# A change to a kernel

A Trainium2 kernel in raw Bass. Each change is traced through the code before it is run; then its result is given, and at the end why.

## The inputs

From the reference program:

~~~python
kernel_name = 'mk_conv_seq_d2_conv_nhwc256_r2_77eefb'
~~~

The reference program's inputs, by name, type and shape:

~~~text
x: float32 [2, 128, 128, 128]
L0_conv_n1_g: float32 [128]
L0_conv_n1_b: float32 [128]
L0_conv_n2_g: float32 [128]
L0_conv_n2_b: float32 [128]
L0_conv_w1: float32 [2, 8, 16, 16]
L0_conv_b1: float32 [2, 8, 16]
L0_conv_w2: float32 [2, 8, 16, 16]
L0_conv_b2: float32 [2, 8, 16]
L0_conv_mw1: float32 [128, 512]
L0_conv_mb1: float32 [512]
L0_conv_mw2: float32 [512, 128]
L0_conv_mb2: float32 [128]
L1_conv_n1_g: float32 [128]
L1_conv_n1_b: float32 [128]
L1_conv_n2_g: float32 [128]
L1_conv_n2_b: float32 [128]
L1_conv_w1: float32 [2, 8, 16, 16]
L1_conv_b1: float32 [2, 8, 16]
L1_conv_w2: float32 [2, 8, 16, 16]
L1_conv_b2: float32 [2, 8, 16]
L1_conv_mw1: float32 [128, 512]
L1_conv_mb1: float32 [512]
L1_conv_mw2: float32 [512, 128]
L1_conv_mb2: float32 [128]
~~~

## The kernel

This version passes the check below. Parts that the changes do not touch are left out, as marked.

~~~python
from contextlib import ExitStack
import numpy as np
import concourse.bass as bass
from concourse import mybir
F32 = mybir.dt.float32
F32R = mybir.dt.float32r
I32 = mybir.dt.int32
ALU = mybir.AluOpType
ACT = mybir.ActivationFunctionType
P = 128
IMAGES, LAYERS = 2, 2
H = W = C = 128
HALF = C // 2
BLOCK = 16
BLOCKS = HALF // BLOCK
LATENT = 4 * C
CHUNKS = LATENT // P
KWS = W // 2
ROWS = 4
TILES = H // ROWS
TOK = ROWS * W
GROUP = 4
CGROUPS = C // GROUP
BATCHES = KWS // GROUP
UNITS = 2 * BATCHES + 2
LN_EPS = 1e-5
LAM = 0.01
DC = float(np.sqrt(H * W))
MAGIC = float(0x5F3759DF - 2 ** 22 - 2 ** 30)
STEPS = [(layer, image) for layer in range(LAYERS) for image in range(IMAGES)]
LAG = 2
PAIRS = TILES // 2
RS = PAIRS + LAG
BATCH = (2, 4, 4, 5, 5, 5, 5, 2)
PRO_POOL = (1, 2, 2, 2, 2, 2, 2, 0)
PRO_ACT = (1, 2, 2, 3, 3, 3, 2, 1)
CHAIN = 12
MASKS = 3 * BLOCKS
CONSTS = 7 * P + MASKS
EVEN = KWS + 1
PB = 8
R_DVE = 20
EARLY = 13
SOON = 24
V_DVE = SOON // 2 + 2
V_ACT = CGROUPS - V_DVE
R_POOL0 = TILES - R_DVE
ROW0_BATCH = 4
Z_DVE0 = TILES - sum(PRO_ACT) - sum(PRO_POOL)
SPEC_IN = 16 * 6
RAW_IN = MLP_IN = 16 * 2
X_CREDIT = 2
def row_of():
    h = np.arange(P)
    h[:HALF], h[HALF] = np.arange(1, HALF + 1), 0
    return h
# ... lines 57 to 59 left out
    turn = 2 * np.pi / P
# ... lines 61 to 80 left out
class Chain:
    def __init__(self, eng, sem):
        self.eng, self.sem, self.base, self.trip, self.n = eng, sem, 0, None, 0
    def add(self, ins):
        ins.then_inc(self.sem, 1)
        self.n += 1
    def settle(self):
        at = self.base + self.n
        self.eng.wait_ge(self.sem, at if self.trip is None else self.trip * self.per + at)
    def enter(self, trip, per, first):
        self.base, self.n, self.trip, self.per = self.base + self.n - first * per, 0, trip, per
    def leave(self, end):
        assert self.n == self.per, self.n
        self.base, self.n, self.trip = self.base + end * self.per, 0, None
def afno(nc, x, consts, params, out):
    ctx = ExitStack()
    with ctx:
        top = [(nc.sbuf_base + 63) // 64 * 64]
        def at(name, shape, offset, dtype=F32):
            return nc.alloc_sbuf_tensor_at(name, shape, dtype, offset=offset)
        def size(shape):
            return int(np.prod(shape[1:])) * 4
        def sb(name, shape, dtype=F32):
            offset = top[0]
            top[0] = (offset + size(shape) + 31) // 32 * 32
            return at(name, shape, offset, dtype)
        def sem(name):
            return ctx.enter_context(nc.semaphore(name))
# ... lines 109 to 120 left out
        def rows_of(s):
            return paired[s % 2]
        def spec_of(s):
            return spectra[(s + 1) % 2]
        def y_of(s):
            return columns_of[s % 2]
        def v_of(s):
            return paired[(s + 1) % 2]
        def resid_of(s):
            return arena[s % 2]
        cst = sb("cst", [P, CONSTS])
        FW, FH, IH, DE, DO, IDENT, REVERSE = (cst[:, i * P:(i + 1) * P] for i in range(7))
# ... lines 133 to 145 left out
        stats = sb("stats", [P, 2, 4 * ROWS, 3])
        rstd = sb("rstd", [P, 2, 4 * ROWS])
# ... lines 148 to 164 left out
        xnext = at("xnext", [P, 4, ROWS, C], o); o += size(xnext.shape)
        gz = at("gz", [P, 4, ROWS, C], o); o += size(gz.shape)
        hn = at("hn", [P, 2, ROWS, C], o); o += size(hn.shape)
        hth = at("hth", [P, 2, TOK], o, F32R); o += size(hth.shape)
        htl = at("htl", [P, 2, TOK], o, F32R); o += size(htl.shape)
        gel = at("gel", [P, 2, CHUNKS, TOK], o); o += size(gel.shape)
        mw1h = at("mw1h", [P, LATENT], o, F32R); o += size(mw1h.shape)
        mw1l = at("mw1l", [P, LATENT], o, F32R); o += size(mw1l.shape)
        mw2 = at("mw2", [P, CHUNKS, C], o); o += size(mw2.shape)
        mb2rep = at("mb2rep", [P, C], o); o += size(mb2rep.shape)
        shift = at("shift", [P, 2, 4 * ROWS], o); o += size(shift.shape)
        assert o <= work_end
        o = arena_at[1]
        pst = at("pst", [P, TILES * ROWS, 3], o); o += size(pst.shape)
        prs = at("prs", [P, TILES * ROWS], o); o += size(prs.shape)
        pnm = at("pnm", [P, TILES * ROWS], o); o += size(pnm.shape)
        pva = at("pva", [P, PB * ROWS], o); o += size(pva.shape)
        pn0 = at("pn0", [P, PB * ROWS], o); o += size(pn0.shape)
        ps = ctx.enter_context(nc.psum_tensor("ps", [P, 8, 512], F32))
        between = nc.dram_tensor("between", [IMAGES, H, W, C], F32).ap()
        aside = nc.dram_tensor("aside", [IMAGES, TILES, W, ROWS, C], F32).ap()
# ... lines 186 to 189 left out
        st_pro, z_dve, z_act, z_pool, gz_done, r_done, r_dve = (
            sem(n) for n in ("st_pro", "z_dve", "z_act", "z_pool", "gz_done", "r_done", "r_dve"))
# ... lines 192 to 196 left out
        ih_mm, v_act, v_dve = sem("ih_mm"), sem("v_act"), sem("v_dve")
        mlp_w, mlp_b_mm, mlp_b = sem("mlp_w"), sem("mlp_b_mm"), sem("mlp_b")
        iw_mm, h2_done, rs_done = sem("iw_mm"), sem("h2_done"), sem("rs_done")
        iw_soon = sem("iw_soon")
        hn_done, t_mm, hi_out, lo_out = sem("hn_done"), sem("t_mm"), sem("hi_out"), sem("lo_out")
        f1_mm, gelu_out, f2_mm, x_out, mb2_done, z_new = (
            sem("f1_mm"), sem("gelu_out"), sem("f2_mm"), sem("x_out"), sem("mb2_done"), sem("z_new"))
        xn_in = [sem(f"xn_in{i}") for i in range(4)]
        x_st = [sem(f"x_st{i}") for i in range(2)]
        row0_in, row0_st = sem("row0_in"), sem("row0_st")
        early_st, late_st = sem("early_st"), sem("late_st")
        gz_st = [sem(f"gz_st{i}") for i in range(4)]
        resid_in = [sem(f"resid_in{i}") for i in range(3)]
        dve_own, pool_own = sem("dve_own"), sem("pool_own")
        source = [x[0], x[1], between[0], between[1]]
        target = [between[0], between[1], out[0], out[1]]
        def tile_of(j, r):
            t = 2 * j + r // 2
            return t * -1 + (TILES - 1) if r % 2 else t
        def rows(dram, h0, n):
            return dram[bass.ds(h0, n), :, :].rearrange("h w c -> w h c")
        def transfers(sp, dram, tile, j, r, done, row0, store):
            last = isinstance(j, int) and 4 * j + r == TILES - 1
            h0 = tile_of(j, r) * ROWS + (1 if r % 2 == 0 or last else 0)
            whole = [(rows(dram, h0, ROWS - last), tile[:, 1:] if last else tile, done)]
            if last:
                whole.append((rows(dram, 0, 1), tile[:, 0:1], row0))
            for far, near, signal in whole:
                sp.dma_start(far if store else near, near if store else far).then_inc(signal, 16)
        block = ctx.enter_context(nc.Block())
        def inverse_std(dve, chain, m2, v, y, t):
            chain.add(dve.tensor_scalar(v, m2, -0.5 / C, -0.5 * LN_EPS, ALU.mult, ALU.add))
            chain.settle()
            chain.add(dve.tensor_scalar(y.bitcast(I32), v.bitcast(I32), -0.5, MAGIC, ALU.mult, ALU.add))
            for _ in range(3):
                chain.settle()
                chain.add(dve.tensor_tensor(t, y, y, ALU.mult))
                chain.settle()
                chain.add(dve.tensor_tensor(t, t, v, ALU.mult))
                chain.settle()
                chain.add(dve.scalar_tensor_tensor(y, t, 1.5, y, ALU.add, ALU.mult))
            chain.settle()
        def spectrum_of(n):
            return n if isinstance(n, int) and n < 2 else n - 2
        def place(c):
            return c % HALF, c // HALF
        def evict_a(copy, s, q, cg, r):
            dst = spec_of(s)[:, :, q, :, bass.ds(GROUP * cg, GROUP)]
            return copy(dst, ps[:, 2 + r].rearrange("p (i k r) -> p k r i", i=GROUP, r=2))
        def pairs(row):
            return row.rearrange("p (t e) -> p t e", e=2)
        def zrow(s, h):
            return rows_of(s)[:, :, bass.ds(h, 1), :].rearrange("p t h e -> p t (h e)")
        RESID_IN = (16 * 4, 16 * 4, 16 * (TILES - 8))
        def by_row(tile):
            return tile.rearrange("p h (t e) -> p h t e", e=2)
        def ztile(s, h0):
            return rows_of(s)[:, :, bass.ds(h0, ROWS), :].rearrange("p t h e -> p h t e")
        def gains(g):
            return pairs(g).unsqueeze(1).to_broadcast([P, ROWS, C // 2, 2])
        def evict_v(copy, s, cg, r):
            n = GROUP // 2
            return copy(v_of(s)[:, bass.ds(n * cg, n), :, :], ps[:, r].rearrange("p (t e h) -> p t h e", t=n, e=2))
        @block.sync
        def _(sp):
            def load_spectral(layer):
                p = params[layer]
                sp.dma_start(wraw[0:HALF], p["blocks"][0:HALF]).then_inc(spec_in, 16)
                for j in range(2):
                    sp.dma_start(wraw[HALF:, :, j], p["blocks"][HALF:, :, 1 - j]).then_inc(spec_in, 16)
                sp.dma_start(vectors[:, 0:3, :], p["vectors"]).then_inc(spec_in, 16)
                b2 = p["b2"].unsqueeze(0).to_broadcast([P, 2, 2, HALF])
                sp.dma_start(b2rep[:, :, :, :], b2).then_inc(spec_in, 16)
                sp.dma_start(betarow[0:1, :], p["n1_b"]).then_inc(spec_in, 16)
            def load_gain(layer):
                sp.dma_start(gain1[:, :], params[layer]["n1_g"].to_broadcast([P, C])).then_inc(gain_in, 16)
            def load_raw(layer):
                sp.dma_start(mw1raw[:, :], params[layer]["mw1"]).then_inc(raw_in, 16)
                sp.dma_start(columns[:, :], params[layer]["columns"]).then_inc(raw_in, 16)
            def load_mlp(layer):
                p = params[layer]
                sp.dma_start(mw2[:, :, :], p["mw2"].rearrange("(m k) c -> k m c", m=CHUNKS)).then_inc(mlp_in, 16)
                sp.dma_start(mb2rep[:, :], p["mb2"].to_broadcast([P, C])).then_inc(mlp_in, 16)
            def load_first(b, a, n, h):
                sp.dma_start(first[:, a:a + n, :], rows(source[0], h, n)).then_inc(x_in[b], 16)
            at_row = [ROWS * sum(BATCH[:b]) for b in range(len(BATCH) + 1)]
            for b in range(len(BATCH)):
                lo, hi = at_row[b], at_row[b + 1]
                if lo <= HALF < hi:
                    load_first(b, lo, HALF - lo, lo + 1)
                    sp.dma_start(first[:, HALF, :], source[0][0]).then_inc(row0_in, 16)
                    load_first(b, HALF + 1, hi - HALF - 1, HALF + 1)
                else:
                    load_first(b, lo, hi - lo, lo + (lo < HALF))
            def slot_of(t):
                return 2 * t if t < TILES // 2 else 2 * (TILES - 1 - t) + 1
            turns = sorted(range(TILES), key=lambda t: 2 * t + 1 if t < R_POOL0 else t - R_POOL0)
            for t in turns:
                if t < R_POOL0:
                    sp.wait_ge(r_done, t + 1)
                else:
                    sp.wait_ge(r_dve, t - R_POOL0 + 1)
                sp.dma_start(aside[0, slot_of(t)], first[:, ROWS * t:ROWS * t + ROWS, :]).then_inc(
                    early_st if t < EARLY else late_st, 16)
            def put_aside(s, j, r):
                sp.wait_ge(r_done, R_POOL0 + TILES * s + 4 * j + r + 1)
                to = aside[(s + 1) % 2, bass.ds(4 * j + r, 1)].rearrange("t w h c -> w (t h) c")
                sp.dma_start(to, gz[:, r]).then_inc(gz_st[r], 16)
            for s, (layer, _) in enumerate(STEPS):
                last = s == len(STEPS) - 1
                if s:
                    for i in range(2):
                        sp.wait_ge(x_st[i], 16 * (TILES // 2) * s)
                    sp.wait_ge(row0_st, 16 * s)
                    for r in range(4):
                        sp.wait_ge(gz_st[r], 16 * (TILES // 4) * s)
# ... lines 313 to 315 left out
                load_raw(layer)
                sp.wait_ge(y_done, (UNITS + 1) * (s + 1))
                load_mlp(layer)
                if not last and STEPS[s + 1][0] != layer:
                    load_gain(layer + 1)
                    load_spectral(layer + 1)
                def load(j, r):
                    sp.wait_ge(r_done, R_POOL0 + TILES * s + 4 * j + r - 3)
                    transfers(sp, source[s + 1], xnext[:, r], j, r, xn_in[r], row0_in, False)
                def store(j, r):
                    sp.wait_ge(x_out, X_CREDIT + TILES * s + 4 * j + r + 1)
                    transfers(sp, target[s], xout[:, r % 2], j, r, x_st[r % 2], row0_st, True)
                if not last:
                    for r in range(4):
                        load(0, r)
                for n in range(TILES):
                    sp.wait_ge(ih_mm, CGROUPS * s + n + 1)
                    sp.dma_start(resid_of(s)[:, ROWS * n:ROWS * n + ROWS, :], aside[s % 2, n]).then_inc(
                        resid_in[min(n // 4, 2)], 16)
                if not last:
                    with sp.Fori(1, TILES // 4 - 1) as j:
                        for r in range(4):
                            store(j - 1, r)
                            load(j, r)
                            put_aside(s, j - 1, r)
                    for r in range(4):
                        store(TILES // 4 - 2, r)
                        load(TILES // 4 - 1, r)
                        put_aside(s, TILES // 4 - 2, r)
                    for r in range(4):
                        store(TILES // 4 - 1, r)
                    for r in range(4):
                        put_aside(s, TILES // 4 - 1, r)
                else:
                    with sp.Fori(0, TILES // 4 - 1) as j:
                        for r in range(4):
                            store(j, r)
                    for r in range(4):
                        store(TILES // 4 - 1, r)
            for i in range(2):
                sp.wait_ge(x_st[i], 16 * (TILES // 2) * len(STEPS))
            sp.wait_ge(row0_st, 16 * len(STEPS))
        @block.tensor
        def _(pe):
            def dc_bias(n):
                pe.wait_ge(spec_built, n + 1)
                if n:
                    pe.wait_ge(h2_done, TILES * IMAGES * n)
                for q in range(2):
                    mm = pe.matmul(ps[:, 7, q:q + 1], w1s[0:HALF, 0, q].rearrange("p r c -> p (r c)"),
                                   beta64[0:HALF, q:q + 1], start=(q == 0), stop=True, skip_group_check=True)
                mm.then_inc(dc_mm, 1)
            def evicted(s, cg):
                if s == 0:
                    pe.wait_ge(a_act, cg + 1)
                elif cg % 2:
                    pe.wait_ge(a_dve, CGROUPS // 2 * (s - 1) + cg // 2 + 1)
                else:
                    pe.wait_ge(a_act, CGROUPS + CGROUPS // 2 * (s - 1) + cg // 2 + 1)
            def dft_w(s):
                if s:
                    pe.wait_ge(z_new, TILES * s)
                else:
                    pe.wait_ge(z_dve, Z_DVE0)
                    pe.wait_ge(z_act, sum(PRO_ACT))
                    pe.wait_ge(z_pool, sum(PRO_POOL))
                for cg in range(CGROUPS):
                    if cg >= 4:
                        evicted(s, cg - 4)
                    for i in range(GROUP):
                        mm = pe.matmul(ps[:, 2 + cg % 4, P * i:P * i + P], rows_of(s)[:, (GROUP * cg + i) // 2, :, i % 2], FW,
                                       start=True, stop=True)
                    mm.then_inc(s1_mm, 1)
            def dft_h(s, n):
                g, q = spectrum_of(n), n % 2
                b = g // 2
                if g >= 2:
                    pe.wait_ge(g_out, 2 * BATCHES * s + g - 1)
                for i in range(GROUP):
                    mm = pe.matmul(ps[:, q, P * i:P * i + P],
                                   spec_of(s)[:, GROUP * b + i, q].rearrange("p r c -> p (r c)"), FH,
                                   start=True, stop=True)
                mm.then_inc(s2_mm, 1)
# ... lines 399 to 405 left out
                def both(dst, src, w_even, w_odd, start):
                    pe.matmul(dst[:, :, 0:EVEN], w_even, src[:, :, 0:EVEN], start=start, stop=True,
                              skip_group_check=True)
                    return pe.matmul(dst[:, :, EVEN:], w_odd, src[:, :, EVEN:], start=False, stop=True,
                                     skip_group_check=True)
# ... lines 411 to 425 left out
            def mix2(s, n):
                q, kws = n % 2, 1 if n in (2, 3) else GROUP
                pe.wait_ge(o_out, UNITS * s + n + 1)
                if n >= 2:
                    pe.wait_ge(v_out, UNITS * s + n - 1)
                for i in range(kws):
                    mm = pe.matmul(ps[:, 4 + q, P * i:P * i + P], osb[:, q, i, :],
                                   w2s[:, q].rearrange("p r c -> p (r c)"), start=True, stop=True)
                mm.then_inc(m2_mm, 1)
# ... lines 435 to 452 left out
            def edges(s):
                pe.wait_ge(t_edge, s + 1)
                for i, m in enumerate((REVERSE, IDENT)):
                    mm = pe.matmul(ps[:, 6, 0:2 * C], m, tedge[:, i].rearrange("p k c -> p (k c)"),
                                   start=(i == 0), stop=(i == 1))
                mm.then_inc(x_mm, 1)
            def turned(s, cg):
                if cg > SOON + 3:
                    pe.wait_ge(v_act, V_ACT * s + cg // 2 + 1 + (cg - SOON - 3) // 2)
                elif cg % 2:
                    pe.wait_ge(v_dve, V_DVE * s + cg // 2 + 1)
                else:
                    pe.wait_ge(v_act, V_ACT * s + cg // 2 + 1)
            def first_pair(s, a, b):
                if a == 0:
                    pe.wait_ge(h2_done, TILES * s)
                for cg in (b - 2, b - 1):
                    turned(s, cg)
                t = slice(GROUP // 2 * a, GROUP // 2 * b)
                for bank, m, h0 in ((6, DE, 0), (7, DO, H - ROWS)):
                    dst = ps[:, bank - (2 if a else 0), 0:ROWS * GROUP * (b - a)]
                    mm = pe.matmul(dst, m, v_of(s)[:, t, h0:h0 + ROWS, :], start=True, stop=True)
                mm.then_inc(iw_soon if a == 0 else iw_mm, 1)
# ... lines 476 to 489 left out
            def mlp_bias(s):
                pe.wait_ge(raw_in, RAW_IN * (s + 1))
                for m in range(CHUNKS):
                    mm = pe.matmul(ps[:, 0, m:m + 1], mw1raw[:, P * m:P * m + P], beta2[:, 0:1],
                                   start=(m == 0), stop=(m == CHUNKS - 1), skip_group_check=True)
                mm.then_inc(mlp_b_mm, 1)
            def idft_w(s, p):
                pe.wait_ge(h2_done, TILES * s + 2 * p)
                even = v_of(s)[:, :, bass.ds(p * ROWS, ROWS), :]
                odd = v_of(s)[:, :, bass.ds(p * -ROWS + (H - ROWS), ROWS), :]
                pe.matmul(ps[:, 6], DE, even, start=True, stop=True)
                if isinstance(p, int) and p == PAIRS - 1:
                    dst = ps[:, 7].rearrange("p (t h e) -> p t h e", h=ROWS, e=2)
                    pe.matmul(dst[:, :, 1:], DO, odd[:, :, 1:], start=True, stop=True, skip_group_check=True)
                    mm = pe.matmul(dst[:, :, 0], DE, odd[:, :, 0], start=False, stop=True, skip_group_check=True)
                else:
                    mm = pe.matmul(ps[:, 7], DO, odd, start=True, stop=True)
                mm.then_inc(iw_mm, 1)
            def turn(s, n, r):
                pe.wait_ge(hn_done, TILES * s + n + 1)
                if not (isinstance(n, int) and n < 2):
                    pe.wait_ge(lo_out, TILES * s + n - 1)
                for i in range(ROWS):
                    mm = pe.transpose(ps[:, 4 + r % 2, P * i:P * i + P], hn[:, r % 2, i, :], IDENT)
                mm.then_inc(t_mm, 1)
            def fc1(s, n, r, m):
                if m == 0:
                    pe.wait_ge(lo_out, TILES * s + n + 1)
                if not (isinstance(n, int) and n == 0 and m < 2):
                    pe.wait_ge(gelu_out, CHUNKS * TILES * s + CHUNKS * n + m - 1)
                h, l = mw1h[:, P * m:P * m + P], mw1l[:, P * m:P * m + P]
                bank = ps[:, 2 + m % 2]
                pe.matmul(bank, h, hth[:, r % 2, :], start=True, stop=False)
                pe.matmul(bank, h, htl[:, r % 2, :], start=False, stop=False)
                pe.matmul(bank, l, hth[:, r % 2, :], start=False, stop=True).then_inc(f1_mm, 1)
            def fc2(s, n, r, m):
                pe.wait_ge(gelu_out, CHUNKS * TILES * s + CHUNKS * n + m + 1)
                if m == 0:
                    pe.wait_ge(x_out, X_CREDIT + TILES * s + n - 1)
                for i in range(ROWS):
                    mm = pe.matmul(ps[:, r % 2, P * i:P * i + P], gel[:, r % 2, m, P * i:P * i + P], mw2[:, m, :],
                                   start=(m == 0 and i == 0), stop=(m == CHUNKS - 1), skip_group_check=True)
                if m == CHUNKS - 1:
                    mm.then_inc(f2_mm, 1)
            def keep_warm(n):
                for _ in range(n):
                    pe.matmul(ps[:, 2, 0:P], IDENT, FH, start=True, stop=True)
            def mlp(s):
                turned(s, SOON + 3)
                first_pair(s, SOON, CGROUPS)
                mlp_bias(s)
                idft_w(s, 1)
                keep_warm(14)
                turn(s, 0, 0)
                keep_warm(5)
                pe.wait_ge(mlp_w, s + 1)
                for m in range(CHUNKS):
                    fc1(s, 0, 0, m)
                    if m == 1:
                        pe.wait_ge(mlp_b, s + 1)
                        turn(s, 1, 1)
                pe.wait_ge(mlp_in, MLP_IN * (s + 1))
                def tile(j, r):
                    n = 4 * j + r
                    known = n if isinstance(j, int) else 4
                    for m in range(CHUNKS):
                        if known + 1 < TILES:
                            fc1(s, n + 1, r + 1, m)
                        fc2(s, n, r, m)
                        if m == 0 and r % 2 == 0 and known + 4 < TILES:
                            idft_w(s, 2 * j + r // 2 + 2)
                        if m == 1 and known + 2 < TILES:
                            turn(s, n + 2, r + 2)
# ... lines 563 to 576 left out
        def _(act):
            def a_out(s, q, j, r):
                act.wait_ge(s1_mm, CGROUPS * s + CGROUPS // 2 * q + 4 * j + r + 1)
                evict_a(act.copy, s, q, 4 * j + r, r).then_inc(a_act, 1)
            def g_copy(s, n, q, first=False):
                act.wait_ge(s2_mm, 2 * BATCHES * s + spectrum_of(n) + 1)
                if first:
                    act.copy(nyq[HALF:P, q], ps[HALF:P, q, 0:P])
                else:
                    act.wait_ge(m1_mm, UNITS * s + n - 1)
                act.copy(gsb[:, q].rearrange("p j k -> p (j k)"), ps[:, q]).then_inc(g_out, 1)
            def e_copy(s, n, q, kws=GROUP):
                act.wait_ge(m1_mm, UNITS * s + n + 1)
                src = ps[:, 2 + q].rearrange("p (j k) -> p j k", j=GROUP)
                act.copy(usb[:, q, 0:kws, 0:EVEN], src[:, 0:kws, 0:EVEN]).then_inc(e_out, 1)
            def o_relu(s, n, q, kws=GROUP, first=False):
                act.wait_ge(u_out, UNITS * s + n + 1)
                if not first:
                    act.wait_ge(m2_mm, UNITS * s + n - 1)
                dst = osb[:, q, 0:kws, :].rearrange("p j k -> p (j k)")
                src = usb[:, q, 0:kws, :].rearrange("p j k -> p (j k)")
                act.activation(dst, src, ACT.Relu, bias=b1v[:, q:q + 1]).then_inc(o_out, 1)
            def v_out_(s, cg, r):
                act.wait_ge(ih_mm, CGROUPS * s + cg + 1)
                evict_v(act.copy, s, cg, r).then_inc(v_act, 1)
            def normal(s, j, r, part):
                n = 4 * j + r
                if part == 0:
                    act.wait_ge(rs_done, RS * s + 2 * j + r // 2 + 1)
                    if not (isinstance(j, int) and n < 2):
                        act.wait_ge(t_mm, TILES * s + n - 1)
# ... lines 608 to 612 left out
                if part:
                    ins.then_inc(hn_done, 1)
            def hi(s, n, r):
                act.wait_ge(t_mm, TILES * s + n + 1)
                act.copy(hth[:, r % 2, :], ps[:, 4 + r % 2]).then_inc(hi_out, 1)
            def gelu(s, n, r, m):
                act.wait_ge(f1_mm, CHUNKS * TILES * s + CHUNKS * n + m + 1)
                if m == 0 and not (isinstance(n, int) and n < 2):
                    act.wait_ge(f2_mm, TILES * s + n - 1)
                act.activation(gel[:, r % 2, m, :], ps[:, 2 + m % 2], ACT.Gelu, bias=mb1f[:, m:m + 1]).then_inc(
                    gelu_out, 1)
# ... lines 624 to 642 left out
            for s in range(len(STEPS)):
# ... lines 644 to 652 left out
                else:
                    act.wait_ge(r_done, R_POOL0)
                    act.wait_ge(r_dve, R_DVE)
                    act.wait_ge(early_st, 16 * EARLY)
# ... lines 657 to 661 left out
                for q in range(2):
                    e_copy(s, 2 + q, q, kws=1)
                    o_relu(s, 2 + q, q, kws=1)
                    if q == 0:
                        g_copy(s, 4, 0)
                def batch(b, last=False):
                    n = 2 * b + 2
                    g_copy(s, n + 1, 1)
                    e_copy(s, n, 0)
                    o_relu(s, n, 0)
                    if not last:
                        g_copy(s, n + 2, 0)
                    e_copy(s, n + 1, 1)
                    o_relu(s, n + 1, 1)
# ... lines 676 to 682 left out
                for cg in (SOON, SOON + 2, *range(SOON + 4, CGROUPS)):
                    v_out_(s, cg, cg % 4)
                for n in range(2):
                    for part in range(2):
                        normal(s, 0, n, part)
                    if n == 0:
                        hi(s, 0, 0)
                act.wait_ge(mlp_b, s + 1)
                for m in range(CHUNKS):
                    if m == 2:
                        hi(s, 1, 1)
                    gelu(s, 0, 0, m)
                def tile(j, r):
                    n = 4 * j + r
                    known = n if isinstance(j, int) else 4
                    for m in range(CHUNKS):
                        if m == 2 and known + 2 < TILES:
                            hi(s, n + 2, (r + 2) % 4)
                        if known + 1 < TILES:
                            gelu(s, n + 1, (r + 1) % 4, m)
                        if m == 0 and known + 2 < TILES:
                            normal(s, j + (r + 2) // 4, (r + 2) % 4, 1)
                        if m == 3 and known + 3 < TILES:
                            normal(s, j + (r + 3) // 4, (r + 3) % 4, 0)
# ... lines 707 to 715 left out
        def _(dve):
            own = Chain(dve, dve_own)
            def scale_spectral(n):
                dve.wait_ge(dc_mm, n + 1)
                own.add(dve.tensor_scalar(dcbias[:, :], ps[:, 7, 0:2], DC, None, ALU.mult))
                own.add(dve.tensor_scalar(betarow[0:1, :], betarow[0:1, :], DC, None, ALU.mult))
                for q in range(2):
                    for kind in range(2):
                        t = w1s[:, kind, q].rearrange("p r c -> p (r c)")
                        own.add(dve.tensor_scalar(t, t, gain64[:, q:q + 1], None, ALU.mult))
                own.settle()
                dve.nop().then_inc(spec_done, 1)
            def bn(buf, row, to):
                for i in range(ROWS - 2, -1, -2):
                    src = buf[:, bass.ds(row + i, 2), :].rearrange("p h c -> p c h")
                    ins = dve.bn_stats(to[:, i:i + 2, :].rearrange("p h k -> p (h k)"), src)
                return ins
# ... lines 733 to 751 left out
            for b in range(len(BATCH)):
                dve.wait_ge(x_in[b], 16 * (1 + (b == ROW0_BATCH)))
                if b == ROW0_BATCH:
                    dve.wait_ge(row0_in, 16)
                t0 = sum(BATCH[:b])
                for i in range(2 * BATCH[b]):
# ... lines 758 to 769 left out
            for b in range(len(BATCH)):
                t0 = sum(BATCH[:b])
                for t in range(t0 + PRO_POOL[b], t0 + BATCH[b] - PRO_ACT[b]):
                    for i in range(ROWS):
                        h = ROWS * t + i
                        ins = dve.tensor_scalar(zrow(0, h), pairs(first[:, h, :]), pst[:, h, 1:2], prs[:, h:h + 1],
                                                ALU.subtract, ALU.mult)
                    ins.then_inc(z_dve, 1)
            scale_spectral(0)
            def a_out(s, q, j, r):
                dve.wait_ge(s1_mm, CGROUPS * s + CGROUPS // 2 * q + 4 * j + r + 1)
                evict_a(dve.tensor_copy, s, q, 4 * j + r, r).then_inc(a_dve, 1)
            def residual(t):
                if t == R_POOL0:
                    dve.wait_ge(gain_in, 16)
                    own.add(dve.tensor_copy(ps[:, 7, C:2 * C], gain1[:, :]))
                    dve.wait_ge(z_dve, Z_DVE0)
                    dve.wait_ge(z_act, sum(PRO_ACT))
                    dve.wait_ge(z_pool, sum(PRO_POOL))
                    own.settle()
                else:
                    dve.wait_ge(r_dve, t - R_POOL0)
                h = slice(ROWS * t, ROWS * t + ROWS)
                tmp = ps[:, 6].rearrange("p (h c) -> p h c", h=ROWS)
                own.add(dve.tensor_tensor(by_row(tmp), ztile(0, ROWS * t), gains(ps[:, 7, C:2 * C]), ALU.mult))
                own.settle()
                dve.tensor_tensor(first[:, h, :], first[:, h, :], tmp, ALU.add).then_inc(r_dve, 1)
            def combine(s, n, q, kws=GROUP):
                dve.wait_ge(e_out, UNITS * s + n + 1)
                odd = ps[:, 2 + q].rearrange("p (j k) -> p j k", j=GROUP)[:, 0:kws, EVEN:]
                u = usb[:, q, 0:kws, :]
                ops = (ALU.add, ALU.subtract) if kws > 1 else (ALU.subtract, ALU.add)
                dve.tensor_tensor(u[:, :, EVEN:], u[:, :, 1:KWS], odd, ops[1])
                ins = dve.tensor_tensor(u[:, :, 1:KWS], u[:, :, 1:KWS], odd, ops[0])
                ins.then_inc(u_out, 1)
# ... lines 805 to 825 left out
            def edges(s):
                dve.wait_ge(y_done, (UNITS + 1) * s + 4)
                own.settle()
                shift = yedge[0:1, 0, 0].rearrange("p c q -> p q c")
                own.add(dve.tensor_tensor(shift, shift, betarow[0:1, :].rearrange("p (q c) -> p q c", q=2), ALU.add))
                own.settle()
                for i, op in enumerate((ALU.add, ALU.subtract)):
                    ins = dve.tensor_tensor(tedge[:, i], yedge[:, :, 0].rearrange("p k c q -> p k (c q)"),
                                            yedge[:, :, 1].rearrange("p k c q -> p k (c q)"), op)
                ins.then_inc(t_edge, 1)
            def edges_out(s):
                dve.wait_ge(x_mm, s + 1)
                dst = y_of(s)[:, :, :, 0:2].rearrange("p q c r -> p r q c")
                src = ps[:, 6, 0:2 * C].rearrange("p (r c q) -> p r q c", r=2, q=2)
                for r in range(2):
                    ins = dve.tensor_scalar(dst[:, r], src[:, r], 0.5, None, ALU.mult)
                ins.then_inc(y_done, 1)
            def v_out_(s, cg, r):
                dve.wait_ge(ih_mm, CGROUPS * s + cg + 1)
                evict_v(dve.tensor_copy, s, cg, r).then_inc(v_dve, 1)
            def split_weights(s):
                dve.wait_ge(raw_in, RAW_IN * (s + 1))
                own.add(dve.tensor_scalar(mw1h[:, :], mw1raw[:, :], gain2[:, 0:1], None, ALU.mult))
                own.settle()
                dve.scalar_tensor_tensor(mw1l[:, :], mw1raw[:, :], gain2[:, 0:1], mw1h[:, :].bitcast(F32),
                                         ALU.mult, ALU.subtract).then_inc(mlp_w, 1)
            def shift_bias(s):
                dve.wait_ge(mlp_b_mm, s + 1)
                dve.tensor_tensor(mb1f[:, :], ps[:, 0, 0:CHUNKS], mb1[:, :], ALU.add).then_inc(mlp_b, 1)
            def first_sums(s, a, b):
                t = slice(GROUP // 2 * a, GROUP // 2 * b)
                top, low = (by_row(resid_of(s)[:, ROWS * e:ROWS * e + ROWS, :])[:, :, t] for e in range(2))
                even, odd = (ps[:, bank - (2 if a else 0), 0:ROWS * GROUP * (b - a)].rearrange(
                    "p (t h e) -> p h t e", h=ROWS, e=2) for bank in (6, 7))
                return top, low, even, odd
            def h2_evens(s, a, b):
                top, low, even, _ = first_sums(s, a, b)
                own.add(dve.tensor_tensor(top, even, top, ALU.add))
                own.add(dve.tensor_tensor(low, even[:, ::-1], low, ALU.add))
            def h2_odds(s, a, b):
                top, low, _, odd = first_sums(s, a, b)
                own.add(dve.tensor_tensor(top, odd[:, ::-1], top, ALU.add))
                own.add(dve.tensor_tensor(low, low, odd, ALU.subtract))
            def h2(s, i, h):
                dve.wait_ge(iw_mm, PAIRS * s + 2 * i + h + 1)
                last = isinstance(i, int) and 2 * i + h == PAIRS - 1
                top, low = (by_row(resid_of(s)[:, bass.ds(ROWS * (4 * i + 2 * h + e), ROWS), :]) for e in range(2))
# ... lines 873 to 886 left out
                ins.then_inc(h2_done, 2)
            def lower(s, n, r):
                dve.wait_ge(hi_out, TILES * s + n + 1)
                dve.tensor_tensor(htl[:, r % 2, :], ps[:, 4 + r % 2], hth[:, r % 2, :].bitcast(F32),
                                  ALU.subtract).then_inc(lo_out, 1)
            def x_new(s, i, r):
                n = 4 * i + r
                known = n if isinstance(i, int) else 4
                dve.wait_ge(f2_mm, TILES * s + n + 1)
                dve.wait_ge(mb2_done, TILES * s + n + 1)
                if not (s == 0 and known < 2):
                    dve.wait_ge(x_st[r % 2], 16 * (TILES // 2 * s) + (n - r % 2) * 8)
                if s and known == 1:
                    dve.wait_ge(row0_st, 16 * s)
                t = resid_of(s)[:, bass.ds(ROWS * n, ROWS), :].rearrange("p h c -> p (h c)")
                dve.tensor_tensor(xout[:, r % 2].rearrange("p h c -> p (h c)"), ps[:, r % 2], t, ALU.add).then_inc(
                    x_out, 1)
            def last_tile(s):
                dve.wait_ge(f2_mm, TILES * (s + 1))
                dve.wait_ge(mb2_done, TILES * (s + 1))
                dve.wait_ge(x_st[1], 16 * (TILES // 2 * (s + 1) - 1))
                t = resid_of(s)[:, ROWS * (TILES - 1):, :].rearrange("p h c -> p (h c)")
                dve.tensor_tensor(xout[:, 1].rearrange("p h c -> p (h c)"), ps[:, 1], t, ALU.add).then_inc(x_out, 1)
            for s in range(len(STEPS)):
# ... lines 911 to 932 left out
                edges(s)
                def batch(b, last=False):
                    for q in range(2):
                        if not (last and q):
                            combine(s, 2 * b + 3 + q, 1 - q)
                        shrink(s, 2 * b + 2 + q, b, q)
# ... lines 939 to 953 left out
                h2_evens(s, 0, SOON)
                v_out_(s, SOON + 3, 3)
                own.settle()
                h2_odds(s, 0, SOON)
                own.settle()
                def pair(i, h):
                    q = 2 * i + h
                    known = q if isinstance(i, int) else 4
                    main = known < PAIRS
                    nxt = not last and known >= LAG
                    if main:
                        if known >= 2:
                            dve.wait_ge(hn_done, TILES * s + 2 * q - 2)
                        if known:
                            h2(s, i, h)
                        else:
                            dve.wait_ge(iw_mm, PAIRS * s + 1)
                            h2_evens(s, SOON, CGROUPS)
                            own.settle()
# ... lines 973 to 975 left out
                    if 1 <= known <= PAIRS:
                        lower(s, 2 * q - 2, (2 * h - 2) % 4)
                    if 3 <= known <= PAIRS or last and known > PAIRS:
                        x_new(s, i + (2 * h - 5) // 4, (2 * h - 5) % 4)
                    if main:
                        dve.wait_ge(h2_done, TILES * s + 2 * q + 2)
                        for e in range(2):
                            ins = bn(resid_of(s), (4 * i + 2 * h + e) * ROWS, stats[:, h, e * ROWS:(e + 1) * ROWS, :])
                    if nxt and known >= 4:
                        dve.wait_ge(z_new, TILES * s + 2 * q - 6)
                    if nxt:
                        for e in range(2):
                            dve.wait_ge(xn_in[2 * h + e], 16 * (TILES // 4 * s + i))
                            if isinstance(i, int) and 2 * (q - LAG) + e == TILES - 1:
                                dve.wait_ge(row0_in, 16 * (s + 2))
                            rows_ = slice((2 + e) * ROWS, (3 + e) * ROWS)
                            ins = bn(xnext[:, 2 * h + e], 0, stats[:, h, rows_, :])
                    if main or nxt:
                        own.add(ins)
                        own.settle()
                        a, b = 0 if main else 2 * ROWS, 4 * ROWS if nxt else 2 * ROWS
                        inverse_std(dve, own, stats[:, h, a:b, 2], var[:, a:b], rstd[:, h, a:b], nt0[:, a:b])
                        dve.scalar_tensor_tensor(shift[:, h, a:b], stats[:, h, a:b, 1], -1.0, rstd[:, h, a:b],
                                                 ALU.mult, ALU.mult).then_inc(rs_done, 1)
                    if 1 <= known <= PAIRS:
                        lower(s, 2 * q - 1, (2 * h - 1) % 4)
                    if known > PAIRS and not last:
                        x_new(s, i + (2 * h - 5) // 4, (2 * h - 5) % 4)
                    if known >= 2:
                        x_new(s, i + (2 * h - 4) // 4, 2 * h)
                pair(0, 0)
                shift_bias(s)
                pair(0, 1)
                dve.wait_ge(resid_in[1], RESID_IN[1] * (s + 1))
# ... lines 1010 to 1021 left out
        def _(pool):
            own = Chain(pool, pool_own)
            def build_spectral(n):
                pool.wait_ge(spec_in, SPEC_IN * (n + 1))
                if n:
                    pool.wait_ge(y_done, (UNITS + 1) * IMAGES * n)
                for dst, raw, cols in ((w1s[:, 0], wraw[:, 0], ((0, 1), (1, 0))), (w1s[:, 1], wraw[:, 0], ((1, 0), (0, 2))),
                                       (w2s[:, :], wraw[:, 1], ((0, 1), (1, 0)))):
# ... lines 1030 to 1035 left out
                own.settle()
                pool.nop().then_inc(spec_built, 1)
            def scale(s, h0, tmp):
                pool.tensor_tensor(by_row(tmp), ztile(s, h0), gains(gain1[:, :]), ALU.mult).then_inc(gz_done, 1)
            def residual(to, xtile, tmp):
                pool.tensor_tensor(to, xtile, tmp, ALU.add).then_inc(r_done, 1)
            pool.wait_ge(mask_in, 16)
            build_spectral(0)
            for b in range(len(BATCH)):
                pool.wait_ge(st_pro, b + 1)
                for t in range(sum(BATCH[:b]), sum(BATCH[:b]) + PRO_POOL[b]):
                    for i in range(ROWS):
# ... lines 1048 to 1050 left out
                    ins.then_inc(z_pool, 1)
            pool.wait_ge(gain_in, 16)
            pool.wait_ge(z_pool, sum(PRO_POOL))
            pool.wait_ge(z_act, sum(PRO_ACT))
            pool.wait_ge(z_dve, Z_DVE0)
            for t in range(R_POOL0):
                if t >= 2:
                    pool.wait_ge(r_done, t - 1)
                h = slice(ROWS * t, ROWS * t + ROWS)
                scale(0, ROWS * t, xout[:, t % 2])
                pool.wait_ge(gz_done, t + 1)
                residual(first[:, h, :], first[:, h, :], xout[:, t % 2])
            for s in range(len(STEPS)):
                last = s == len(STEPS) - 1
                if not last and STEPS[s + 1][0] != STEPS[s][0]:
                    pool.wait_ge(gain_in, 16 * 2)
                    build_spectral(STEPS[s + 1][0])
                pool.wait_ge(mlp_in, MLP_IN * (s + 1))
                def z_rows(j, r):
                    h0 = ROWS * tile_of(j, r)
                    for k in range(ROWS):
                        row = (2 + r % 2) * ROWS + k
                        ins = pool.tensor_scalar(zrow(s + 1, h0 + k), pairs(xnext[:, r, k, :]), rstd[:, r // 2, row:row + 1],
                                                 shift[:, r // 2, row:row + 1], ALU.mult, ALU.add)
                    ins.then_inc(z_new, 1)
                def bias(s, j, r):
                    t = resid_of(s)[:, bass.ds(ROWS * (4 * j + r), ROWS), :]
                    b = mb2rep[:, :].unsqueeze(1).to_broadcast([P, ROWS, C])
                    pool.tensor_tensor(t, t, b, ALU.add).then_inc(mb2_done, 1)
                def ready(j, r):
                    pool.wait_ge(rs_done, RS * s + 2 * (j + 1) + r // 2 + 1)
                def scaled(j, r):
                    m = 4 * j + r
                    pool.wait_ge(z_new, TILES * s + m + 1)
                    if s or m >= 4:
                        pool.wait_ge(gz_st[r], 16 * (TILES // 4 * s + j))
                    scale(s + 1, ROWS * tile_of(j, r), gz[:, r])
                def added(j, r):
                    pool.wait_ge(gz_done, R_POOL0 + TILES * s + 4 * j + r + 1)
                    residual(gz[:, r], xnext[:, r], gz[:, r])
                def biased(n):
                    pool.wait_ge(hn_done, TILES * s + n + 1)
                    bias(s, n // 4, n % 4)
                for n in range(TILES):
                    j, r = n // 4 - 1, n % 4
                    if j >= 0 and not last:
                        ready(j, r)
                        z_rows(j, r)
                        scaled(j, r)
                    if n >= 2:
                        biased(n - 2)
                    if j >= 0 and not last:
                        added(j, r)
                j = TILES // 4 - 1
                if not last:
                    ready(j, 0)
                    z_rows(j, 0)
                    z_rows(j, 1)
                for n in (TILES - 2, TILES - 1):
                    biased(n)
                if not last:
                    ready(j, 2)
                    z_rows(j, 2)
                    z_rows(j, 3)
                    scaled(j, 0)
                    for r in range(4):
                        if r < 3:
                            scaled(j, r + 1)
                        added(j, r)
    return nc
_PARAMS = ["n1_g", "n1_b", "n2_g", "n2_b", "w1", "b1", "w2", "b2", "mw1", "mb1", "mw2", "mb2"]
def kernel(**inputs):
    import numpy as _np
# ... lines 1124 to 1128 left out
    def given(name, a):
        a = _np.ascontiguousarray(a)
        arrays[f"in_{name}_dram"] = a
        return nc.dram_tensor(f"in_{name}_dram", a.shape, _mybir.dt.from_np(a.dtype), kind="ExternalInput").ap()
    def laid_out(layer):
        p = {n: _np.asarray(inputs[f"L{layer}_conv_{n}"]) for n in _PARAMS}
        def twice(a):
            return _np.concatenate([a, a], 0)
        def by_row(w):
            return w.reshape(2, 2, HALF, BLOCK).transpose(2, 0, 1, 3)
# ... lines 1139 to 1153 left out
    out = nc.dram_tensor("out_0_dram", (IMAGES, H, W, C), _mybir.dt.float32, kind="ExternalOutput").ap()
# ... lines 1155 to 1158 left out
~~~

## The check

Each version is built for the chip and then run in the instruction-level simulator with its race detector on. The run must end, and the outputs must be finite and agree with the reference within bounds. A version can fail by a data race, a semaphore race, a deadlock, NaN or inf, wrong values, a read of memory that it has not written, or a refusal by the build. The simulator fills memory that was never written with NaN and refuses most reads of bytes that still belong to an earlier tile.

## Change 1, to the kernel above

~~~diff
--- before.py
+++ after.py
@@ -30,7 +30,8 @@
 STEPS = [(layer, image) for layer in range(LAYERS) for image in range(IMAGES)]
 LAG = 2
 PAIRS = TILES // 2
-RS = PAIRS + LAG
+RS = PAIRS + 1
+Z_POOL = TILES - 2
 BATCH = (2, 4, 4, 5, 5, 5, 5, 2)
 PRO_POOL = (1, 2, 2, 2, 2, 2, 2, 0)
 PRO_ACT = (1, 2, 2, 3, 3, 3, 2, 1)
@@ -172,6 +173,7 @@
         mw1l = at("mw1l", [P, LATENT], o, F32R); o += size(mw1l.shape)
         mw2 = at("mw2", [P, CHUNKS, C], o); o += size(mw2.shape)
         mb2rep = at("mb2rep", [P, C], o); o += size(mb2rep.shape)
+        xlast = at("xlast", [P, 2, ROWS, C], o); o += size(xlast.shape)
         shift = at("shift", [P, 2, 4 * ROWS], o); o += size(shift.shape)
         assert o <= work_end
         o = arena_at[1]
@@ -203,7 +205,7 @@
             sem("f1_mm"), sem("gelu_out"), sem("f2_mm"), sem("x_out"), sem("mb2_done"), sem("z_new"))
         xn_in = [sem(f"xn_in{i}") for i in range(4)]
         x_st = [sem(f"x_st{i}") for i in range(2)]
-        row0_in, row0_st = sem("row0_in"), sem("row0_st")
+        last_in, row0_in, row0_st = sem("last_in"), sem("row0_in"), sem("row0_st")
         early_st, late_st = sem("early_st"), sem("late_st")
         gz_st = [sem(f"gz_st{i}") for i in range(4)]
         resid_in = [sem(f"resid_in{i}") for i in range(3)]
@@ -322,6 +324,9 @@
                 def load(j, r):
                     sp.wait_ge(r_done, R_POOL0 + TILES * s + 4 * j + r - 3)
                     transfers(sp, source[s + 1], xnext[:, r], j, r, xn_in[r], row0_in, False)
+                def load_last():
+                    for r in (2, 3):
+                        transfers(sp, source[s + 1], xlast[:, r - 2], TILES // 4 - 1, r, last_in, row0_in, False)
                 def store(j, r):
                     sp.wait_ge(x_out, X_CREDIT + TILES * s + 4 * j + r + 1)
                     transfers(sp, target[s], xout[:, r % 2], j, r, x_st[r % 2], row0_st, True)
@@ -338,9 +343,11 @@
                             store(j - 1, r)
                             load(j, r)
                             put_aside(s, j - 1, r)
+                    load_last()
                     for r in range(4):
                         store(TILES // 4 - 2, r)
-                        load(TILES // 4 - 1, r)
+                        if r < 2:
+                            load(TILES // 4 - 1, r)
                         put_aside(s, TILES // 4 - 2, r)
                     for r in range(4):
                         store(TILES // 4 - 1, r)
@@ -374,7 +381,8 @@
                     pe.wait_ge(a_act, CGROUPS + CGROUPS // 2 * (s - 1) + cg // 2 + 1)
             def dft_w(s):
                 if s:
-                    pe.wait_ge(z_new, TILES * s)
+                    pe.wait_ge(z_new, Z_POOL * s)
+                    pe.wait_ge(z_dve, Z_DVE0 + 2 * s)
                 else:
                     pe.wait_ge(z_dve, Z_DVE0)
                     pe.wait_ge(z_act, sum(PRO_ACT))
@@ -545,9 +553,10 @@
                 pe.wait_ge(mlp_w, s + 1)
                 for m in range(CHUNKS):
                     fc1(s, 0, 0, m)
+                    if m == 0:
+                        turn(s, 1, 1)
                     if m == 1:
                         pe.wait_ge(mlp_b, s + 1)
-                        turn(s, 1, 1)
                 pe.wait_ge(mlp_in, MLP_IN * (s + 1))
                 def tile(j, r):
                     n = 4 * j + r
@@ -689,7 +698,7 @@
                         hi(s, 0, 0)
                 act.wait_ge(mlp_b, s + 1)
                 for m in range(CHUNKS):
-                    if m == 2:
+                    if m == 1:
                         hi(s, 1, 1)
                     gelu(s, 0, 0, m)
                 def tile(j, r):
@@ -960,7 +969,7 @@
                     q = 2 * i + h
                     known = q if isinstance(i, int) else 4
                     main = known < PAIRS
-                    nxt = not last and known >= LAG
+                    nxt = not last and LAG <= known <= PAIRS
                     if main:
                         if known >= 2:
                             dve.wait_ge(hn_done, TILES * s + 2 * q - 2)
@@ -982,22 +991,38 @@
                         for e in range(2):
                             ins = bn(resid_of(s), (4 * i + 2 * h + e) * ROWS, stats[:, h, e * ROWS:(e + 1) * ROWS, :])
                     if nxt and known >= 4:
-                        dve.wait_ge(z_new, TILES * s + 2 * q - 6)
+                        dve.wait_ge(z_new, Z_POOL * s + 2 * q - 6)
                     if nxt:
                         for e in range(2):
-                            dve.wait_ge(xn_in[2 * h + e], 16 * (TILES // 4 * s + i))
-                            if isinstance(i, int) and 2 * (q - LAG) + e == TILES - 1:
-                                dve.wait_ge(row0_in, 16 * (s + 2))
+                            dve.wait_ge(xn_in[2 * h + e], 16 * ((TILES // 4 - h) * s + i))
                             rows_ = slice((2 + e) * ROWS, (3 + e) * ROWS)
                             ins = bn(xnext[:, 2 * h + e], 0, stats[:, h, rows_, :])
+                    if nxt and known == PAIRS:
+                        dve.wait_ge(hn_done, TILES * s + TILES - 2)
+                        dve.wait_ge(row0_in, 16 * (s + 2))
+                        dve.wait_ge(last_in, 16 * 2 * (s + 1))
+                        for e in range(2):
+                            ins = bn(xlast[:, e], 0, stats[:, h, e * ROWS:(e + 1) * ROWS, :])
+                    if known == 1:
+                        lower(s, 1, 1)
                     if main or nxt:
                         own.add(ins)
                         own.settle()
-                        a, b = 0 if main else 2 * ROWS, 4 * ROWS if nxt else 2 * ROWS
+                        a, b = 0, 4 * ROWS if nxt else 2 * ROWS
                         inverse_std(dve, own, stats[:, h, a:b, 2], var[:, a:b], rstd[:, h, a:b], nt0[:, a:b])
                         dve.scalar_tensor_tensor(shift[:, h, a:b], stats[:, h, a:b, 1], -1.0, rstd[:, h, a:b],
                                                  ALU.mult, ALU.mult).then_inc(rs_done, 1)
-                    if 1 <= known <= PAIRS:
+                    if nxt and known == PAIRS:
+                        dve.wait_ge(rs_done, RS * (s + 1))
+                        for e in range(2):
+                            h0 = ROWS * tile_of(TILES // 4 - 1, 2 + e)
+                            for k in range(ROWS):
+                                row = e * ROWS + k
+                                ins = dve.tensor_scalar(zrow(s + 1, h0 + k), pairs(xlast[:, e, k, :]),
+                                                        rstd[:, h, row:row + 1], shift[:, h, row:row + 1],
+                                                        ALU.mult, ALU.add)
+                            ins.then_inc(z_dve, 1)
+                    if 1 < known <= PAIRS:
                         lower(s, 2 * q - 1, (2 * h - 1) % 4)
                     if known > PAIRS and not last:
                         x_new(s, i + (2 * h - 5) // 4, (2 * h - 5) % 4)
@@ -1081,13 +1106,17 @@
                     pool.wait_ge(rs_done, RS * s + 2 * (j + 1) + r // 2 + 1)
                 def scaled(j, r):
                     m = 4 * j + r
-                    pool.wait_ge(z_new, TILES * s + m + 1)
+                    if m < Z_POOL:
+                        pool.wait_ge(z_new, Z_POOL * s + m + 1)
+                    else:
+                        pool.wait_ge(z_dve, Z_DVE0 + 2 * s + m - Z_POOL + 1)
                     if s or m >= 4:
                         pool.wait_ge(gz_st[r], 16 * (TILES // 4 * s + j))
                     scale(s + 1, ROWS * tile_of(j, r), gz[:, r])
                 def added(j, r):
-                    pool.wait_ge(gz_done, R_POOL0 + TILES * s + 4 * j + r + 1)
-                    residual(gz[:, r], xnext[:, r], gz[:, r])
+                    m = 4 * j + r
+                    pool.wait_ge(gz_done, R_POOL0 + TILES * s + m + 1)
+                    residual(gz[:, r], xnext[:, r] if m < Z_POOL else xlast[:, r - 2], gz[:, r])
                 def biased(n):
                     pool.wait_ge(hn_done, TILES * s + n + 1)
                     bias(s, n // 4, n % 4)
@@ -1102,16 +1131,12 @@
                     if j >= 0 and not last:
                         added(j, r)
                 j = TILES // 4 - 1
+                for n in (TILES - 2, TILES - 1):
+                    biased(n)
                 if not last:
                     ready(j, 0)
                     z_rows(j, 0)
                     z_rows(j, 1)
-                for n in (TILES - 2, TILES - 1):
-                    biased(n)
-                if not last:
-                    ready(j, 2)
-                    z_rows(j, 2)
-                    z_rows(j, 3)
                     scaled(j, 0)
                     for r in range(4):
                         if r < 3:
~~~

### Trace

1. Hunks in order.
 - Constants: RS goes from 18 to 17 (PAIRS = 16); new Z_POOL = 30.
 - `xlast` [P, 2, 4, 128] is placed between mb2rep and shift, so shift moves up 4096 bytes.
 - New semaphore last_in.
 - sync: `load_last`, and `load(7, r)` only for r < 2.
 - tensor: dft_w waits on z_new and z_dve; `turn(s, 1, 1)` moves from m = 1 to m = 0.
 - scalar: `hi(s, 1, 1)` moves from m = 2 to m = 1.
 - vector: nxt is cut at pair 16; xn_in counts change; pair 16 also takes xlast statistics and writes z for tiles 30 and 31; lower(1) moves earlier.
 - pool: scaled and added split at Z_POOL; biased(30), biased(31) come before ready(7, 0); z_rows for 30 and 31 go.

2. Space. xlast adds 4 KiB under `assert o <= work_end`. The start of o and work_end lie in omitted lines (148 to 164 and 109 to 120), so no total can be formed.

3. Who writes xlast? Slot r = 2 gives h0 = 60 + 1, one transfer of 4 rows into xlast[:, 0], +16 on last_in. Slot r = 3 has `last` true (4*7+3 = 31): rows 65..67 into tile[:, 1:], +16 on last_in, and row 0 into tile[:, 0:1], +16 on row0_in. The whole tile is written. DVE waits `last_in, 16 * 2 * (s + 1)`, the full sum of both DMAs, and `row0_in, 16 * (s + 2)` (one prologue load plus one per step). The Trainium skill warns that a partial total on a shared DMA semaphore proves nothing; here only the complete total is awaited, and the next step's pair is issued only behind that wait, through z_dve and the r_done that load(6, 3) waits for.

4. Can load_last overwrite xlast while the preceding step reads it? It follows load(6, 3), which waited r_done at 12 + 32s + 24, beyond every residual of step s-1. Those residuals read xlast last and followed z_dve, so DVE's reads are over too. Closed.

5. xn_in counts. Slots 0 and 1 get 8 loads per step, slots 2 and 3 get 7 (j = 0..6). The wait is 16*((8 - h)*s + i). At s = 1, q = 2 (i = 1, h = 0): 16*9, the first load of the step. At q = 15 (i = 7, h = 1): 16*14, the seventh. At q = 16: 16*16. All match.

6. rs_done. Pairs 0..15 give 16, and pair 16 gives the 17th in a step that is not last. ready(7, 0) asks 17s + 17; normal(n = 31) asks 17s + 16. DVE's `RS * (s + 1)` is that 17th, so shift has landed before its new tensor_scalar reads it; inverse_std ends in settle, so rstd has too.

7. Slot reuse at pair 16 (h = 0). Rows 0..7 of stats, rstd and shift last served tiles 28 and 29; the wait `hn_done ... TILES - 2` covers both normalisations. Rows 8..15 last served next-tiles 24 and 25; z_new at 30s + 26 covers them. The slice a = 0, b = 16 fits both statistics groups: xlast fills 0..7, xnext 8..15.

8. Does DVE's zrow write hit v still being read? rows_of(s+1) is paired[(s+1)%2], the same buffer as v_of(s). tile_of(7, 2) = 15 and tile_of(7, 3) = 16, rows 60..67. These are read by idft_w(15): even 60..63, odd 64..67. h2 in pair 15 on DVE waited iw_mm at 16s + 16, whose increment is on the final matmul, and matmuls complete in order. Ordered.

9. z counts. Pool performs 28 tiles in its loop and two after: 30 = Z_POOL. DVE adds 2 per step. dft_w(s) asks 30s and Z_DVE0 + 2s. scaled(30) asks Z_DVE0 + 2s + 1, scaled(31) one more. Through z_dve, pool's read of xlast in added is also behind last_in and row0_in.

10. Deadlock from pool's reorder? biased(31) waits hn_done 32, coming from normal(31) in ACT's tile 29, after gelu(30, 0). That needs fc1(30), so lower(30), which pair 16 issues before its nxt part, as it does x_new(27). x_new(27) needs bias 27, given in pool's n = 29. Pair 16's nxt part needs z_new 26 (pool n = 29), hn_done 30 (normal(29) in ACT's tile 27, after gelu(28, 0) and so behind lower(28) of pair 15), load(7, 0) and load(7, 1) (r_done of tiles 24 and 25, stores of x_out 24 and 25 from pairs 14 and 15), and load_last, which needs no new event. Pool's tail then needs only the 17th rs_done and z_dve from pair 16. x_new(28) at the end of pair 16 uses bias 28 from pool n = 30. No cycle.

11. Early turn(1). It writes bank 5 after hn_done 2, thus after pair 0's rs_done. The odd sums of first_pair(SOON, CGROUPS) are read from bank 5; the line that reads them is in omitted 973-975, before pair 0's statistics. The mlp_b wait still precedes fc2 into bank 0. ACT's hi(1) comes after gelu(0, 0), needing f1_mm 1 and mlp_b; fc1(0, 0) needs lower(0), early in pair 1, and shift_bias precedes pair 1. Then lower(1) receives hi_out 2. Nothing in hi(1) needs pair 1's rs_done, which now follows it. For split_weights, its call is unseen, but the former lower(1) already depended on mlp_w and no hidden line lies between the two positions. lower does not rebind `ins`, so own.add still marks bn.

12. Loop forms. In a symbolic trip known = 4, so neither `known == PAIRS` nor `known == 1` applies, and the chain count per trip is unchanged. At s = 3 nxt is false, ins is not used in pair 16, and the moved biased calls are unconditional. Pair 17 keeps its x_new(29) and x_new(30).

13. Next-step reuse of the work region: lines 644 to 652 and 657 to 661, with any ACT wait for r_done, are omitted. Last reads of xlast end at the same r_done count that formerly closed xnext[2] and xnext[3].

14. New operands: tensor_scalar on VectorE with SBUF fp32 input and two fp32 [P, 1] scalars, the same dtype as the Trainium skill requires for two pointer scalars. Legal.

15. Weighing. No printed line yields a fault. The riskiest new access is DVE writing rows 60..67 of v's buffer, closed by h2's iw_mm wait in pair 15; residual doubt lies in the unseen space bound and region aliases. The forecast is a pass.

Verdict before the run: it passes the check (chance of passing: 83 in 100).

### Result

The version passed the check.

## Why change 1 passed

A near version failed with a semaphore race:

~~~text
SemaphoreRace: DVE (I-11084) waits for semaphore $161 xn_in3 >= 112, which can be met by SP (I-414) (incremented it to 112) and also by SP (I-428) (incremented it to 128): on hardware the wait may pass after either.
~~~

From that version to this one:

~~~diff
--- before.py
+++ after.py
@@ -206,5 +206,5 @@
         xn_in = [sem(f"xn_in{i}") for i in range(4)]
         x_st = [sem(f"x_st{i}") for i in range(2)]
-        row0_in, row0_st = sem("row0_in"), sem("row0_st")
+        last_in, row0_in, row0_st = sem("last_in"), sem("row0_in"), sem("row0_st")
         early_st, late_st = sem("early_st"), sem("late_st")
         gz_st = [sem(f"gz_st{i}") for i in range(4)]
@@ -327,5 +327,5 @@
                 def load_last():
                     for r in (2, 3):
-                        transfers(sp, source[s + 1], xlast[:, r - 2], TILES // 4 - 1, r, xn_in[r], row0_in, False)
+                        transfers(sp, source[s + 1], xlast[:, r - 2], TILES // 4 - 1, r, last_in, row0_in, False)
                 def store(j, r):
                     sp.wait_ge(x_out, X_CREDIT + TILES * s + 4 * j + r + 1)
@@ -995,5 +995,5 @@
                     if nxt:
                         for e in range(2):
-                            dve.wait_ge(xn_in[2 * h + e], 16 * (TILES // 4 * s + i))
+                            dve.wait_ge(xn_in[2 * h + e], 16 * ((TILES // 4 - h) * s + i))
                             rows_ = slice((2 + e) * ROWS, (3 + e) * ROWS)
                             ins = bn(xnext[:, 2 * h + e], 0, stats[:, h, rows_, :])
@@ -1001,6 +1001,6 @@
                         dve.wait_ge(hn_done, TILES * s + TILES - 2)
                         dve.wait_ge(row0_in, 16 * (s + 2))
+                        dve.wait_ge(last_in, 16 * 2 * (s + 1))
                         for e in range(2):
-                            dve.wait_ge(xn_in[2 + e], 16 * (TILES // 4) * (s + 1))
                             ins = bn(xlast[:, e], 0, stats[:, h, e * ROWS:(e + 1) * ROWS, :])
                     if known == 1:
~~~

The easiest place to break was the arrival signal of the two `xlast` loads. `load_last()` is issued on the sync queue before `store(TILES // 4 - 2, r)`, with no wait of its own. It therefore runs right behind the seventh load of slots 2 and 3.

In the near version it signalled `xn_in[r]`. Slot 3 at s = 0 then reached 16 * 7 = 112 by its last `xnext` load and 128 by the `xlast` load. DVE's wait for 112 guards the read of `xnext[:, 3]`. Nothing ordered the second DMA's increment after that wait or after the increments that the wait counted, so either increment could meet it. The message names this: `xn_in3 >= 112`, met at 112 and also at 128.

The passing version gives those loads `last_in`. The rule, from the message and also from the DMA page of the Trainium skill, is that transfers in flight together on one semaphore do not tell which has landed. `last_in` does carry two DMAs at once, but DVE waits only for `16 * 2 * (s + 1)`, the sum of both. With the eighth signal gone, slots 2 and 3 count 7 per step, hence `16 * ((TILES // 4 - h) * s + i)`: 112 at s = 0, i = 7, h = 1, and 16 * 14 at s = 1.

On a chip. No chip run of this version is shown, and a pass in the simulator leaves that open.

The trace in hindsight. The forecast was right. Steps 3 and 5 decided it: step 3 accepts `last_in` only because the full sum is awaited, and step 5 recounts 8 and 7 loads per slot. Step 3 did not ask what sharing `xn_in` would have done. Step 10's list for pool's tail leaves out the `gz_st` waits in `scaled`, which the change did not alter. Steps 2 and 13 rested on left-out lines, and step 11 partly: the odd sums before pair 0's statistics and the call of `split_weights` are not printed. The result settles the space assertion and, in the simulator, the unseen reuse of the work region.

To carry over. When a change adds a DMA that is issued ahead with no wait, check that its semaphore is not one on which a reader waits for an earlier DMA's count, unless its increment is ordered after that wait or after the increments that the wait counts. If loads move to another semaphore, recount the per-step total of the one they left.
